# A change to a kernel

A Trainium2 kernel in raw Bass. Each change is traced through the code before it is run; then its result is given, and at the end why.

## The inputs

From the reference program:

~~~python
kernel_name = 'mk_dlrm_tower_d1_rec_r8_7f6306'
~~~

The reference program's inputs, by name, type and shape:

~~~text
r_dense_features: float32 [512, 128]
ids: int32 [512, 26]
tbl_0: float32 [125000, 128]
tbl_1: float32 [1000, 128]
tbl_2: float32 [12500, 128]
tbl_3: float32 [12500, 128]
tbl_4: float32 [12500, 128]
tbl_5: float32 [1250, 128]
tbl_6: float32 [1000, 128]
tbl_7: float32 [12500, 128]
tbl_8: float32 [12500, 128]
tbl_9: float32 [1250, 128]
tbl_10: float32 [12500, 128]
tbl_11: float32 [12500, 128]
tbl_12: float32 [1250, 128]
tbl_13: float32 [12500, 128]
tbl_14: float32 [1000, 128]
tbl_15: float32 [1250, 128]
tbl_16: float32 [1250, 128]
tbl_17: float32 [1250, 128]
tbl_18: float32 [1000, 128]
tbl_19: float32 [1000, 128]
tbl_20: float32 [1000, 128]
tbl_21: float32 [1000, 128]
tbl_22: float32 [1000, 128]
tbl_23: float32 [1250, 128]
tbl_24: float32 [1250, 128]
tbl_25: float32 [1250, 128]
W_top1: float32 [607, 512]
b_top1: float32 [512]
W_top2: float32 [512, 256]
b_top2: float32 [256]
W_top3: float32 [256, 1]
~~~

## The kernel

This version passes the check below.

~~~python
from contextlib import ExitStack
import concourse.bass as bass
from concourse import mybir
F32 = mybir.dt.float32
I32 = mybir.dt.int32
U32 = mybir.dt.uint32
F32R = mybir.dt.float32r
ALU = mybir.AluOpType
ACT = mybir.ActivationFunctionType
P = 128
B = 512
D = 128
F = 26
N = F + 1
TILES = B // P
H1, H2 = 512, 256
QUAD = 32
QUADS = P // QUAD
BLOCKS = P // QUADS
CHUNKS = 4
FIRST_R, LAST_R = 16, 20
REPEAT = LAST_R - FIRST_R + 1
ROWS = N + REPEAT
UNDER = [(0, 0, 4, 21, ROWS), (1, 0, 4, 16, ROWS), (2, 0, 2, 25, ROWS), (2, 2, 4, 10, ROWS), (3, 0, 4, 12, ROWS)]
OVER = [(0, 0, 4, 0, 21), (1, 0, 4, 4, 21), (2, 0, 2, 8, 21), (2, 2, 4, 21, 10), (3, 0, 4, 23, 10)]
TABLE_ROWS = [125000, 1000, 12500, 12500, 12500, 1250, 1000, 12500, 12500, 1250, 12500, 12500, 1250,
              12500, 1000, 1250, 1250, 1250, 1000, 1000, 1000, 1000, 1000, 1250, 1250, 1250]
LOOKED_UP = 11
TP = 125
SPREAD = 112
by_size = sorted(range(F), key=lambda f: TABLE_ROWS[f])
LOOKUPS = by_size[:LOOKED_UP]
GATHERED = by_size[LOOKED_UP:]
SLOT_TABLE = [None] + GATHERED + LOOKUPS
TURNED = 1 + len(GATHERED)
NBLK = [TABLE_ROWS[f] // TP for f in LOOKUPS]
MAX_BLOCKS = max(NBLK)
SIZES = sorted(set(NBLK))
RAW = 3
PARTS = 2
HOT = 16
BY_SCALAR = 2
PER_COMPARE = 4
SUMS = 4
FIRST_HOT = [sum(NBLK[:j]) for j in range(LOOKED_UP)]
BY_VECTOR = [n - BY_SCALAR for n in NBLK]
assert all(TABLE_ROWS[f] % TP == 0 for f in LOOKUPS)
PER_GROUP = 4
GROUPS = [list(range(a, a + PER_GROUP)) for a in range(0, TURNED, PER_GROUP)]
assert TURNED == FIRST_R
NG = len(GROUPS)
TURNS = [(t, g) for t in range(TILES) for g in range(NG)]
QUARTERS = H1 // P
HALVES = 2
HALF = BLOCKS // HALVES
PAIRS = P // 2
KEEP = 2
IDS_PARTS = [(0, 1), (1, 4), (4, LOOKED_UP)]
WEIGHTS_AFTER = 6
LOOK_TURNS = [(step, n) for n in range(LOOKED_UP) for step in ("look", "turn")]
TENSOR_STEPS = LOOK_TURNS + [
    ("products", 0), ("turn", 11), ("products", 1), ("turn", 12), ("layer1", 0), ("turn", 13), ("products", 2),
    ("layer2", 0), ("layer1", 1), ("turn", 14), ("layer3", 0), ("layer2", 1), ("turn", 15), ("products", 3),
    ("layer3", 1), ("layer1", 2), ("layer2", 2), ("layer1", 3), ("layer3", 2), ("layer2", 3), ("layer3", 3),
]
VECTOR_STEPS = [
    ("weights", 0), ("products", 0), ("turn", 11), ("products", 1), ("turn", 12), ("turn", 13), ("products", 2),
    ("turn", 14), ("layer3", 0), ("turn", 15), ("products", 3), ("layer3", 1), ("layer3", 2), ("layer3", 3),
]
SCALAR_STEPS = [
    ("products", 0), ("products", 1), ("layer1", 0), ("products", 2), ("layer2", 0), ("layer1", 1), ("layer2", 1),
    ("products", 3), ("layer1", 2), ("layer2", 2), ("layer1", 3), ("layer2", 3),
]
def product_rows():
    held = {}
    for k, c0, c1, m, rows in UNDER + OVER:
        for c in range(c0, c1):
            for n in range(rows):
                held[c, QUAD * k + n] = (n if n < N else n - N + FIRST_R, m + c - c0)
    where, seen = {}, set()
    for at, (n, m) in sorted(held.items()):
        if n != m and (min(n, m), max(n, m)) not in seen:
            seen.add((min(n, m), max(n, m)))
            where[at] = (n, m)
    assert len(seen) == N * (N - 1) // 2
    return where
def dlrm_tower(nc, dense, idx_rows, ids_look, tables, w1, w2, small, out):
    with ExitStack() as ctx:
        def sb(name, shape, dt=F32):
            return ctx.enter_context(nc.sbuf_tensor(name, shape, dt))
        def psum(name, shape):
            return ctx.enter_context(nc.psum_tensor(name, shape, F32))
        def sem(name):
            return ctx.enter_context(nc.semaphore(name))
        idx = sb("idx", [P, TILES, F], I32)
        dense_rows = sb("dense_rows", [P, TILES, D])
        vecs = sb("vecs", [P, KEEP, TURNED - 1, D])
        vecs_t = sb("vecs_t", [P, TILES, PAIRS, ROWS, 2])
        dense_t = sb("dense_t", [P, TILES, P])
        ident = sb("ident", [P, P])
        w1_sb = sb("w1_sb", [P, 2 + CHUNKS, H1])
        w2_sb = sb("w2_sb", [P, H1 // P, H2])
        small_sb = sb("small_sb", [P, 8])
        b1_col, b2_col, w3_col = small_sb[:, 0:4], small_sb[:, 4:6], small_sb[:, 6:8]
        prods = sb("prods", [P, 2, CHUNKS, P])
        h1 = sb("h1", [P, 2, H1 // P, P])
        h2 = sb("h2", [P, 2, H2 // P, P])
        ids_all = sb("ids_all", [P, LOOKED_UP, B], I32)
        row_of = sb("row_of", [P, len(SIZES), MAX_BLOCKS])
        table = sb("table", [P, RAW, MAX_BLOCKS, D])
        table_hi = sb("table_hi", [P, PARTS, MAX_BLOCKS, D], F32R)
        table_lo = sb("table_lo", [P, PARTS, MAX_BLOCKS, D], F32R)
        one_hot = sb("one_hot", [P, HOT, B], F32R)
        distance = sb("distance", [P, BY_SCALAR, B])
        one = sb("one", [P, 1])
        warm = sb("warm", [P, 1])
        y_sb = distance[0:1, 0, :]
        turned = [psum(f"turned{i}", [P, PER_GROUP, P]) for i in range(2)]
        gram = [psum(f"gram{i}", [P, HALVES, 512]) for i in range(2)]
        gram_cols = [g[:, :, 0:N * HALF].rearrange("p h (m b) -> p h m b", b=HALF) for g in gram]
        looked_up = [g[:, h, :] for h in range(HALVES) for g in gram]
        h1_ps = psum("h1_ps", [P, H1 // P, P])
        h2_ps = psum("h2_ps", [P, H1 // P, P])
        rows_ps = h2_ps[:, 2, 0:len(SIZES) * MAX_BLOCKS].rearrange("p (i c) -> p i c", c=MAX_BLOCKS)
        idx_in = sem("idx_in")
        dense_in = sem("dense_in")
        w_in = sem("w_in")
        ids_in = [sem(f"ids_in{i}") for i in range(len(IDS_PARTS))]
        table_in = [sem(f"table_in{i}") for i in range(RAW)]
        rows_ok = sem("rows_ok")
        hi_ok = sem("hi_ok")
        lo_ok = sem("lo_ok")
        rows_ps_ok = sem("rows_ps_ok")
        one_ok = sem("one_ok")
        hot_dve = sem("hot_dve")
        hot_act = sem("hot_act")
        distance_ok = sem("distance_ok")
        hot_used = sem("hot_used")
        look_out = sem("look_out")
        gathered = [[sem(f"gathered{t}_{g}") for g in range(NG)] for t in range(TILES)]
        ident_zero = sem("ident_zero")
        ident_ok = sem("ident_ok")
        w_dense_ok = sem("w_dense_ok")
        turned_ok = sem("turned_ok")
        slots_act = sem("slots_act")
        slots_dve = sem("slots_dve")
        gram_ok = sem("gram_ok")
        prods_dve = sem("prods_dve")
        prods_act = sem("prods_act")
        h1_ok = sem("h1_ok")
        h1_out = sem("h1_out")
        h2_ok = sem("h2_ok")
        h2_out = sem("h2_out")
        y_ok = sem("y_ok")
        y_out = sem("y_out")
        stored = sem("stored")
        BY_ENGINE = (QUADS // 2) * (len(UNDER) + len(OVER))
        def looked(j):
            return FIRST_HOT[j] + NBLK[j]
        def outs(first, n):
            return sum(2 if i % NG == 0 else 1 for i in range(first, n + 1))
        def turn_is_out(engine, n):
            if n < LOOKED_UP:
                engine.wait_ge(slots_act, outs(0, n))
            else:
                engine.wait_ge(slots_dve, outs(LOOKED_UP, n))
        def load_table(engine, j):
            f = LOOKUPS[j]
            rows = tables[f].rearrange("(p c) d -> p c d", p=TP)
            if j >= RAW:
                engine.wait_ge(lo_ok, j - RAW + 1)
            for a, b in [(0, SPREAD), (SPREAD, TP)]:
                engine.dma_start(table[a:b, j % RAW, 0:NBLK[j], :], rows[a:b]).then_inc(table_in[j % RAW], 16)
        def copy_slots(engine, copy, done, n):
            t, g = TURNS[n]
            engine.wait_ge(turned_ok, n + 1)
            slots = GROUPS[g]
            src = turned[n % 2][:].rearrange("d s (r x) -> d s r x", x=2)
            if g == 0:
                copy(dense_t[:, t, :], turned[n % 2][:, 0, :]).then_inc(done, 1)
            copy(vecs_t[:, t, :, slots[0]:slots[-1] + 1, :].rearrange("d r s x -> d s r x"),
                 src[:, 0:len(slots)]).then_inc(done, 1)
        def copy_products(engine, copy, done, t, quads):
            engine.wait_ge(gram_ok, t + 1)
            if t >= 2:
                engine.wait_ge(h1_ok, t - 1)
            def move(q, k, c0, c1, m, rows):
                src = gram_cols[t % 2][QUAD * q:QUAD * q + rows, :, m:m + c1 - c0, :]
                dst = prods[QUAD * k:QUAD * k + rows, t % 2, c0:c1, QUAD * q:QUAD * (q + 1)]
                return copy(dst.rearrange("p c (h b) -> p c h b", h=HALVES), src.rearrange("p h c b -> p c h b"))
            for q in quads:
                for part in UNDER:
                    move(q, *part).then_inc(done, 1)
            for i, q in enumerate(quads):
                for n, part in enumerate(OVER):
                    engine.wait_ge(done, BY_ENGINE * t + len(UNDER) * i + n + 1)
                    move(q, *part).then_inc(done, 1)
        block = ctx.enter_context(nc.Block())
        @block.sync
        def _(sp):
            def load_ids(i):
                a, b = IDS_PARTS[i]
                sp.dma_start(ids_all[:, a:b, :].rearrange("p j b -> p (j b)"),
                             ids_look[0:1, a * B:b * B].to_broadcast([P, (b - a) * B])).then_inc(ids_in[i], 16)
            sp.dma_start(idx[:], idx_rows).then_inc(idx_in, 16)
            load_ids(0)
            sp.dma_start(dense_rows[:], dense).then_inc(dense_in, 16)
            load_table(sp, 1)
            load_ids(1)
            load_table(sp, 2)
            load_ids(2)
            for j in range(3, LOOKED_UP):
                load_table(sp, j)
                if j == WEIGHTS_AFTER:
                    sp.dma_start(w1_sb[:], w1).then_inc(w_in, 16)
                    sp.dma_start(w2_sb[:], w2).then_inc(w_in, 16)
                    sp.dma_start(small_sb[:], small).then_inc(w_in, 16)
            sp.wait_ge(y_out, TILES)
            sp.dma_start(out.rearrange("b o -> o b"), y_sb).then_inc(stored, 16)
            sp.wait_ge(stored, 16)
        @block.gpsimd
        def _(pool):
            def gather(t, g):
                if t >= KEEP:
                    pool.wait_ge(turned_ok, NG * (t - KEEP) + g + 1)
                for s in GROUPS[g]:
                    if s:
                        f = SLOT_TABLE[s]
                        nc.gpsimd.indirect_dma_start(
                            out=vecs[:, t % KEEP, s - 1, :], out_offset=None, in_=tables[f],
                            in_offset=bass.IndirectOffsetOnAxis(
                                ap=idx[:, t, f:f + 1].bitcast(U32), axis=0),
                        ).then_inc(gathered[t][g], 16)
            for i, nb in enumerate(SIZES):
                nc.gpsimd.iota(row_of[:, i, 0:nb], pattern=[[1, nb]], base=0, channel_multiplier=nb,
                               allow_small_or_imprecise_dtypes=True).then_inc(rows_ok, 1)
            nc.gpsimd.memset(ident[:], 0.0).then_inc(ident_zero, 1)
            pool.wait_ge(ident_zero, 1)
            nc.gpsimd.affine_select(out=ident[:], in_=ident[:], compare_op=ALU.not_equal, fill=1.0, base=0,
                                    pattern=[[-1, P]], channel_multiplier=1).then_inc(ident_ok, 1)
            pool.wait_ge(idx_in, 16)
            for t, g in TURNS:
                gather(t, g)
        @block.tensor
        def _(pe):
            def mlp1(t):
                pe.wait_ge(prods_dve, BY_ENGINE * (t + 1))
                pe.wait_ge(prods_act, BY_ENGINE * (t + 1))
                if t == 0:
                    pe.wait_ge(w_in, 48)
                    pe.wait_ge(w_dense_ok, 1)
                if t >= 1:
                    pe.wait_ge(h1_out, QUARTERS * t)
                for o in range(QUARTERS):
                    cols = slice(o * P, (o + 1) * P)
                    nc.tensor.matmul(h1_ps[:, o, :], w1_sb[:, 0, cols], dense_t[:, t, :], start=True, stop=False)
                    for c in range(CHUNKS):
                        mm = nc.tensor.matmul(h1_ps[:, o, :], w1_sb[:, 2 + c, cols], prods[:, t % 2, c, :],
                                              start=False, stop=(c == CHUNKS - 1))
                mm.then_inc(h1_ok, 1)
            def mlp2(t):
                pe.wait_ge(h1_out, QUARTERS * (t + 1))
                if t >= 1:
                    pe.wait_ge(y_out, t)
                for o in range(H2 // P):
                    for c in range(H1 // P):
                        mm = nc.tensor.matmul(h2_ps[:, o, :], w2_sb[:, c, o * P:(o + 1) * P], h1[:, t % 2, c, :],
                                              start=(c == 0), stop=(c == H1 // P - 1))
                mm.then_inc(h2_ok, 1)
            def mlp3(t):
                pe.wait_ge(h2_out, 2 * (t + 1))
                for c in range(H2 // P):
                    mm = nc.tensor.matmul(h2_ps[0:1, 3, :], w3_col[:, c:c + 1], h2[:, t % 2, c, :],
                                          start=(c == 0), stop=(c == H2 // P - 1))
                mm.then_inc(y_ok, 1)
            def turn(n):
                t, g = TURNS[n]
                slots = GROUPS[g]
                if n == 0:
                    pe.wait_ge(ident_ok, 1)
                    pe.wait_ge(dense_in, 16)
                pe.wait_ge(gathered[t][g], 16 * sum(s > 0 for s in slots))
                if n >= 2:
                    turn_is_out(pe, n - 2)
                for i, s in enumerate(slots):
                    mm = nc.tensor.transpose(turned[n % 2][:, i, :],
                                             vecs[:, t % KEEP, s - 1, :] if s else dense_rows[:, t, :], ident[:])
                mm.then_inc(turned_ok, 1)
            def look_up(j):
                if j >= SUMS:
                    pe.wait_ge(look_out, j - SUMS + 1)
                pe.wait_ge(hi_ok, j + 1)
                for c in range(NBLK[j]):
                    k = FIRST_HOT[j] + c
                    if c < BY_VECTOR[j]:
                        pe.wait_ge(hot_dve, sum(BY_VECTOR[:j]) + c + 1)
                    else:
                        pe.wait_ge(hot_act, BY_SCALAR * j + c - BY_VECTOR[j] + 1)
                    nc.tensor.matmul(looked_up[j % SUMS], table_hi[0:TP, j % PARTS, c, :], one_hot[0:TP, k % HOT, :],
                                     start=(c == 0), stop=False)
                pe.wait_ge(lo_ok, j + 1)
                for c in range(NBLK[j]):
                    k = FIRST_HOT[j] + c
                    nc.tensor.matmul(looked_up[j % SUMS], table_lo[0:TP, j % PARTS, c, :], one_hot[0:TP, k % HOT, :],
                                     start=False, stop=(c == NBLK[j] - 1)).then_inc(hot_used, 1)
            def products(t):
                turn_is_out(pe, min(NG * (t + 1), LOOKED_UP) - 1)
                turn_is_out(pe, NG * (t + 1) - 1)
                if t == 0:
                    pe.wait_ge(look_out, LOOKED_UP)
                if t >= 2:
                    pe.wait_ge(prods_dve, BY_ENGINE * (t - 1))
                    pe.wait_ge(prods_act, BY_ENGINE * (t - 1))
                for blk in range(BLOCKS):
                    for q in range(QUADS):
                        r = QUAD * q + blk
                        x = vecs_t[:, t, r // 2, :, r % 2]
                        mm = nc.tensor.matmul(
                            gram_cols[t % 2][QUAD * q:QUAD * q + ROWS, blk // HALF, :, blk % HALF],
                            x[:, 0:ROWS], x[:, 0:N], start=True, stop=True)
                mm.then_inc(gram_ok, 1)
            for step, i in TENSOR_STEPS:
                if step == "turn":
                    turn(i)
                elif step == "look":
                    look_up(i)
                elif step == "products":
                    products(i)
                elif step == "layer1":
                    mlp1(i)
                elif step == "layer2":
                    mlp2(i)
                else:
                    mlp3(i)
        @block.vector
        def _(dve):
            def copy_y(t):
                dve.wait_ge(y_ok, t + 1)
                nc.vector.tensor_copy(y_sb[:, t * P:(t + 1) * P], h2_ps[0:1, 3, :]).then_inc(y_out, 1)
            def make_one_hot(j):
                for i, (a, b) in enumerate(IDS_PARTS):
                    if j == a:
                        dve.wait_ge(ids_in[i], 16)
                c = 0
                while c < BY_VECTOR[j]:
                    k = FIRST_HOT[j] + c
                    n = min(PER_COMPARE, BY_VECTOR[j] - c, HOT - k % HOT)
                    if k + n > HOT:
                        dve.wait_ge(hot_used, k + n - HOT)
                    nc.vector.tensor_tensor(
                        one_hot[0:TP, k % HOT:k % HOT + n, :], ids_all[0:TP, j:j + 1, :].to_broadcast([TP, n, B]),
                        rows_ps[0:TP, SIZES.index(NBLK[j]), c:c + n].unsqueeze(2).to_broadcast([TP, n, B]),
                        ALU.is_equal).then_inc(hot_dve, n)
                    c += n
            def split_table(j):
                dve.wait_ge(hi_ok, j + 1)
                if j >= PARTS:
                    dve.wait_ge(hot_used, looked(j - PARTS))
                nc.vector.tensor_tensor(table_lo[0:TP, j % PARTS, 0:NBLK[j], :], table[0:TP, j % RAW, 0:NBLK[j], :],
                                        table_hi[0:TP, j % PARTS, 0:NBLK[j], :].bitcast(F32),
                                        ALU.subtract).then_inc(lo_ok, 1)
            nc.vector.memset(one[:], 1.0).then_inc(one_ok, 1)
            dve.wait_ge(rows_ok, len(SIZES))
            for i, nb in enumerate(SIZES):
                nc.vector.tensor_copy(rows_ps[0:TP, i, 0:nb], row_of[0:TP, i, 0:nb]).then_inc(rows_ps_ok, 1)
            dve.wait_ge(rows_ps_ok, len(SIZES))
            for j in range(LOOKED_UP):
                make_one_hot(j)
                split_table(j)
            for step, i in VECTOR_STEPS:
                if step == "turn":
                    copy_slots(dve, nc.vector.tensor_copy, slots_dve, i)
                elif step == "products":
                    copy_products(dve, nc.vector.tensor_copy, prods_dve, i, [0, 1])
                elif step == "weights":
                    dve.wait_ge(w_in, 48)
                    nc.vector.tensor_tensor(w1_sb[:, 0, :], w1_sb[:, 0, :], w1_sb[:, 1, :], ALU.add)\
                        .then_inc(w_dense_ok, 1)
                else:
                    copy_y(i)
        @block.scalar
        def _(act):
            def relu1(t):
                if t == 0:
                    act.wait_ge(w_in, 48)
                if t >= 2:
                    act.wait_ge(h2_ok, t - 1)
                act.wait_ge(h1_ok, t + 1)
                for o in range(H1 // P):
                    nc.scalar.activation(h1[:, t % 2, o, :], h1_ps[:, o, :], ACT.Relu,
                                         bias=b1_col[:, o:o + 1]).then_inc(h1_out, 1)
            def relu2(t):
                if t >= 2:
                    act.wait_ge(y_ok, t - 1)
                act.wait_ge(h2_ok, t + 1)
                for o in range(H2 // P):
                    nc.scalar.activation(h2[:, t % 2, o, :], h2_ps[:, o, :], ACT.Relu,
                                         bias=b2_col[:, o:o + 1]).then_inc(h2_out, 1)
            def table_hi_part(j):
                act.wait_ge(table_in[j % RAW], 32 * (j // RAW + 1))
                if j >= PARTS:
                    act.wait_ge(hot_used, looked(j - PARTS))
                nc.scalar.copy(table_hi[0:TP, j % PARTS, 0:NBLK[j], :], table[0:TP, j % RAW, 0:NBLK[j], :])\
                    .then_inc(hi_ok, 1)
            def slots_of_lookup(j):
                act.wait_ge(hot_used, looked(j))
                s = TURNED + j
                again = s + N - FIRST_R if s <= LAST_R else s
                slots = vecs_t[:, :, :, s:again + 1:N - FIRST_R, :].rearrange("p t r s x -> p s (t r) x")
                sums = looked_up[j % SUMS].rearrange("p (s r x) -> p s r x", s=1, x=2)
                nc.scalar.copy(slots, sums.to_broadcast(slots.shape)).then_inc(look_out, 1)
            def make_one_hot_blocks(j):
                if j == 0:
                    act.wait_ge(rows_ok, len(SIZES))
                for i, (a, b) in enumerate(IDS_PARTS):
                    if j == a:
                        act.wait_ge(ids_in[i], 16)
                for i in range(BY_SCALAR):
                    c = BY_VECTOR[j] + i
                    if j:
                        act.wait_ge(hot_act, BY_SCALAR * (j - 1) + i + 1)
                    at = row_of[0:TP, SIZES.index(NBLK[j]), c:c + 1]
                    nc.scalar.activation(distance[0:TP, i, :], ids_all[0:TP, j, :], ACT.Square, bias=at,
                                         scale=-1.0).then_inc(distance_ok, 1)
                for i in range(BY_SCALAR):
                    k = FIRST_HOT[j] + BY_VECTOR[j] + i
                    act.wait_ge(distance_ok, BY_SCALAR * j + i + 1)
                    if k >= HOT:
                        act.wait_ge(hot_used, k - HOT + 1)
                    nc.scalar.activation(one_hot[0:TP, k % HOT, :], distance[0:TP, i, :], ACT.Relu, bias=one[0:TP],
                                         scale=-1.0).then_inc(hot_act, 1)
            act.wait_ge(one_ok, 1)
            nc.scalar.activation(warm[:], one[:], ACT.Relu)
            load_table(act, 0)
            make_one_hot_blocks(0)
            for j in range(PARTS):
                table_hi_part(j)
            make_one_hot_blocks(1)
            for j in range(LOOKED_UP):
                slots_of_lookup(j)
                if j + PARTS < LOOKED_UP:
                    table_hi_part(j + PARTS)
                    make_one_hot_blocks(j + PARTS)
                copy_slots(act, nc.scalar.copy, slots_act, j)
            for step, t in SCALAR_STEPS:
                if step == "products":
                    copy_products(act, nc.scalar.copy, prods_act, t, [2, 3])
                elif step == "layer1":
                    relu1(t)
                else:
                    relu2(t)
def kernel(**inputs):
    import numpy as np
    import concourse.bacc as bacc
    from concourse.bass_utils import run_bass_kernel_spmd
    nc = bacc.Bacc("TRN2", target_bir_lowering=False, num_devices=1)
    arrays = {}
    def given(name, a):
        a = np.ascontiguousarray(a)
        arrays[name] = a
        return nc.dram_tensor(name, a.shape, mybir.dt.from_np(a.dtype), kind="ExternalInput").ap()
    w = np.asarray(inputs["W_top1"])
    w1 = np.zeros((P, 2 + CHUNKS, H1), w.dtype)
    w1[:, 0] = w[0:D]
    w1[:, 1] = w[w.shape[0] - D:]
    number = {}
    for n in range(N):
        for m in range(n + 1, N):
            number[n, m] = len(number)
    feature = [0] + [1 + f for f in SLOT_TABLE[1:]]
    for (c, p), pair in product_rows().items():
        w1[p, 2 + c] = w[D + number[tuple(sorted(feature[s] for s in pair))]]
    w2 = np.asarray(inputs["W_top2"]).reshape(H1 // P, P, H2).transpose(1, 0, 2)
    cols = [np.asarray(inputs[k]).reshape(-1, P).T for k in ("b_top1", "b_top2", "W_top3")]
    ids = np.asarray(inputs["ids"])
    dense = given("dense", np.asarray(inputs["r_dense_features"]).reshape(TILES, P, D).transpose(1, 0, 2))
    idx_rows = given("idx_rows", ids.reshape(TILES, P, F).transpose(1, 0, 2))
    ids_look = given("ids_look", ids.T[LOOKUPS].reshape(1, LOOKED_UP * B))
    tables = [given(f"tbl_{f}", inputs[f"tbl_{f}"]) for f in range(F)]
    w1 = given("w1", w1)
    w2 = given("w2", w2)
    small = given("small", np.concatenate(cols, axis=1))
    out = nc.dram_tensor("y", (B, 1), F32, kind="ExternalOutput").ap()
    dlrm_tower(nc, dense, idx_rows, ids_look, tables, w1, w2, small, out)
    r = run_bass_kernel_spmd(nc, [arrays], core_ids=[0])
    return r.results[0]["y"]
~~~

## The check

Each version is built for the chip and then run in the instruction-level simulator with its race detector on. The run must end, and the outputs must be finite and agree with the reference within bounds. A version can fail by a data race, a semaphore race, a deadlock, NaN or inf, wrong values, a read of memory that it has not written, or a refusal by the build. The simulator fills memory that was never written with NaN and refuses most reads of bytes that still belong to an earlier tile. The race detector takes semaphore waits and drains, with what follows from them, as order. Queue order serves between TensorE's matmuls and transposes, except in the row-tile case below; on another engine it does not order a compute instruction's write after an earlier compute instruction's read, whatever the distance. It also counts as data races, when nothing orders them, two engines on one PSUM bank and 32-partition quadrant, reads included; two matmuls from different row tiles of one tiling mode into one bank and quadrant; and two Pool instructions in which different Q7 cores both read or both write the same 16 partitions, the cores being counted from each operand's start partition. A wait on an engine's compute instruction covers its earlier compute instructions. Most reads of SBUF or PSUM bytes last written under another tensor's name are refused, padding included.

## Change 1, to the kernel above

~~~diff
--- before.py
+++ after.py
@@ -55,7 +55,6 @@
 HALF = BLOCKS // HALVES
 PAIRS = P // 2
 KEEP = 2
-IDS_PARTS = [(0, 1), (1, 4), (4, LOOKED_UP)]
 WEIGHTS_AFTER = 6
 LOOK_TURNS = [(step, n) for n in range(LOOKED_UP) for step in ("look", "turn")]
 TENSOR_STEPS = LOOK_TURNS + [
@@ -105,7 +104,9 @@
         prods = sb("prods", [P, 2, CHUNKS, P])
         h1 = sb("h1", [P, 2, H1 // P, P])
         h2 = sb("h2", [P, 2, H2 // P, P])
-        ids_all = sb("ids_all", [P, LOOKED_UP, B], I32)
+        ids_int = sb("ids_int", [LOOKED_UP, B], I32)
+        ids_f = sb("ids_f", [LOOKED_UP, B], F32R)
+        spread = sb("spread", [LOOKED_UP, LOOKED_UP, P], F32R)
         row_of = sb("row_of", [P, len(SIZES), MAX_BLOCKS])
         table = sb("table", [P, RAW, MAX_BLOCKS, D])
         table_hi = sb("table_hi", [P, PARTS, MAX_BLOCKS, D], F32R)
@@ -121,16 +122,18 @@
         looked_up = [g[:, h, :] for h in range(HALVES) for g in gram]
         h1_ps = psum("h1_ps", [P, H1 // P, P])
         h2_ps = psum("h2_ps", [P, H1 // P, P])
-        rows_ps = h2_ps[:, 2, 0:len(SIZES) * MAX_BLOCKS].rearrange("p (i c) -> p i c", c=MAX_BLOCKS)
+        ids_ps = [ps[:].rearrange("p o r -> p (o r)") for ps in (h1_ps, h2_ps)]
         idx_in = sem("idx_in")
         dense_in = sem("dense_in")
         w_in = sem("w_in")
-        ids_in = [sem(f"ids_in{i}") for i in range(len(IDS_PARTS))]
+        ids_in = sem("ids_in")
+        ids_f_ok = sem("ids_f_ok")
+        spread_ok = sem("spread_ok")
+        ids_ok = sem("ids_ok")
         table_in = [sem(f"table_in{i}") for i in range(RAW)]
         rows_ok = sem("rows_ok")
         hi_ok = sem("hi_ok")
         lo_ok = sem("lo_ok")
-        rows_ps_ok = sem("rows_ps_ok")
         one_ok = sem("one_ok")
         hot_dve = sem("hot_dve")
         hot_act = sem("hot_act")
@@ -198,17 +201,11 @@
         block = ctx.enter_context(nc.Block())
         @block.sync
         def _(sp):
-            def load_ids(i):
-                a, b = IDS_PARTS[i]
-                sp.dma_start(ids_all[:, a:b, :].rearrange("p j b -> p (j b)"),
-                             ids_look[0:1, a * B:b * B].to_broadcast([P, (b - a) * B])).then_inc(ids_in[i], 16)
             sp.dma_start(idx[:], idx_rows).then_inc(idx_in, 16)
-            load_ids(0)
+            sp.dma_start(ids_int[:], ids_look).then_inc(ids_in, 16)
+            load_table(sp, 1)
             sp.dma_start(dense_rows[:], dense).then_inc(dense_in, 16)
-            load_table(sp, 1)
-            load_ids(1)
             load_table(sp, 2)
-            load_ids(2)
             for j in range(3, LOOKED_UP):
                 load_table(sp, j)
                 if j == WEIGHTS_AFTER:
@@ -286,6 +283,11 @@
                     mm = nc.tensor.transpose(turned[n % 2][:, i, :],
                                              vecs[:, t % KEEP, s - 1, :] if s else dense_rows[:, t, :], ident[:])
                 mm.then_inc(turned_ok, 1)
+            def spread_ids(j):
+                if j >= 2:
+                    pe.wait_ge(hot_dve, sum(BY_VECTOR[:j - 1]))
+                    pe.wait_ge(distance_ok, BY_SCALAR * (j - 1))
+                nc.tensor.matmul(ids_ps[j % 2], spread[:, j, :], ids_f[:], start=True, stop=True).then_inc(ids_ok, 1)
             def look_up(j):
                 if j >= SUMS:
                     pe.wait_ge(look_out, j - SUMS + 1)
@@ -298,6 +300,8 @@
                         pe.wait_ge(hot_act, BY_SCALAR * j + c - BY_VECTOR[j] + 1)
                     nc.tensor.matmul(looked_up[j % SUMS], table_hi[0:TP, j % PARTS, c, :], one_hot[0:TP, k % HOT, :],
                                      start=(c == 0), stop=False)
+                if j + 2 < LOOKED_UP:
+                    spread_ids(j + 2)
                 pe.wait_ge(lo_ok, j + 1)
                 for c in range(NBLK[j]):
                     k = FIRST_HOT[j] + c
@@ -319,6 +323,10 @@
                             gram_cols[t % 2][QUAD * q:QUAD * q + ROWS, blk // HALF, :, blk % HALF],
                             x[:, 0:ROWS], x[:, 0:N], start=True, stop=True)
                 mm.then_inc(gram_ok, 1)
+            pe.wait_ge(spread_ok, 1)
+            pe.wait_ge(ids_f_ok, 1)
+            for j in range(2):
+                spread_ids(j)
             for step, i in TENSOR_STEPS:
                 if step == "turn":
                     turn(i)
@@ -338,9 +346,7 @@
                 dve.wait_ge(y_ok, t + 1)
                 nc.vector.tensor_copy(y_sb[:, t * P:(t + 1) * P], h2_ps[0:1, 3, :]).then_inc(y_out, 1)
             def make_one_hot(j):
-                for i, (a, b) in enumerate(IDS_PARTS):
-                    if j == a:
-                        dve.wait_ge(ids_in[i], 16)
+                dve.wait_ge(ids_ok, j + 1)
                 c = 0
                 while c < BY_VECTOR[j]:
                     k = FIRST_HOT[j] + c
@@ -348,8 +354,9 @@
                     if k + n > HOT:
                         dve.wait_ge(hot_used, k + n - HOT)
                     nc.vector.tensor_tensor(
-                        one_hot[0:TP, k % HOT:k % HOT + n, :], ids_all[0:TP, j:j + 1, :].to_broadcast([TP, n, B]),
-                        rows_ps[0:TP, SIZES.index(NBLK[j]), c:c + n].unsqueeze(2).to_broadcast([TP, n, B]),
+                        one_hot[0:TP, k % HOT:k % HOT + n, :],
+                        ids_ps[j % 2][0:TP, :].unsqueeze(1).to_broadcast([TP, n, B]),
+                        row_of[0:TP, SIZES.index(NBLK[j]), c:c + n].unsqueeze(2).to_broadcast([TP, n, B]),
                         ALU.is_equal).then_inc(hot_dve, n)
                     c += n
             def split_table(j):
@@ -360,10 +367,10 @@
                                         table_hi[0:TP, j % PARTS, 0:NBLK[j], :].bitcast(F32),
                                         ALU.subtract).then_inc(lo_ok, 1)
             nc.vector.memset(one[:], 1.0).then_inc(one_ok, 1)
+            dve.wait_ge(ident_ok, 1)
+            nc.vector.tensor_copy(spread[:], ident[0:LOOKED_UP, 0:LOOKED_UP].unsqueeze(2).to_broadcast(spread.shape))\
+                .then_inc(spread_ok, 1)
             dve.wait_ge(rows_ok, len(SIZES))
-            for i, nb in enumerate(SIZES):
-                nc.vector.tensor_copy(rows_ps[0:TP, i, 0:nb], row_of[0:TP, i, 0:nb]).then_inc(rows_ps_ok, 1)
-            dve.wait_ge(rows_ps_ok, len(SIZES))
             for j in range(LOOKED_UP):
                 make_one_hot(j)
                 split_table(j)
@@ -412,15 +419,13 @@
             def make_one_hot_blocks(j):
                 if j == 0:
                     act.wait_ge(rows_ok, len(SIZES))
-                for i, (a, b) in enumerate(IDS_PARTS):
-                    if j == a:
-                        act.wait_ge(ids_in[i], 16)
+                act.wait_ge(ids_ok, j + 1)
                 for i in range(BY_SCALAR):
                     c = BY_VECTOR[j] + i
                     if j:
                         act.wait_ge(hot_act, BY_SCALAR * (j - 1) + i + 1)
                     at = row_of[0:TP, SIZES.index(NBLK[j]), c:c + 1]
-                    nc.scalar.activation(distance[0:TP, i, :], ids_all[0:TP, j, :], ACT.Square, bias=at,
+                    nc.scalar.activation(distance[0:TP, i, :], ids_ps[j % 2][0:TP, :], ACT.Square, bias=at,
                                          scale=-1.0).then_inc(distance_ok, 1)
                 for i in range(BY_SCALAR):
                     k = FIRST_HOT[j] + BY_VECTOR[j] + i
@@ -432,10 +437,11 @@
             act.wait_ge(one_ok, 1)
             nc.scalar.activation(warm[:], one[:], ACT.Relu)
             load_table(act, 0)
-            make_one_hot_blocks(0)
+            act.wait_ge(ids_in, 16)
+            nc.scalar.copy(ids_f[:], ids_int[:]).then_inc(ids_f_ok, 1)
             for j in range(PARTS):
                 table_hi_part(j)
-            make_one_hot_blocks(1)
+                make_one_hot_blocks(j)
             for j in range(LOOKED_UP):
                 slots_of_lookup(j)
                 if j + PARTS < LOOKED_UP:
@@ -475,7 +481,7 @@
     ids = np.asarray(inputs["ids"])
     dense = given("dense", np.asarray(inputs["r_dense_features"]).reshape(TILES, P, D).transpose(1, 0, 2))
     idx_rows = given("idx_rows", ids.reshape(TILES, P, F).transpose(1, 0, 2))
-    ids_look = given("ids_look", ids.T[LOOKUPS].reshape(1, LOOKED_UP * B))
+    ids_look = given("ids_look", ids.T[LOOKUPS])
     tables = [given(f"tbl_{f}", inputs[f"tbl_{f}"]) for f in range(F)]
     w1 = given("w1", w1)
     w2 = given("w2", w2)
~~~

### Trace

1. The diff, hunk by hunk.
 - `IDS_PARTS` is removed.
 - `ids_all` (128 partitions) becomes `ids_int` [11, 512] I32, `ids_f` [11, 512] F32R and `spread` [11, 11, 128] F32R.
 - `rows_ps` in `h2_ps` is removed. `ids_ps` names `h1_ps` and `h2_ps` flattened to [128, 512]. Semaphores `ids_in` (now single), `ids_f_ok`, `spread_ok` and `ids_ok` come in; `rows_ps_ok` goes.
 - SP loads `ids_int` once, and `load_table(sp, 1)` moves ahead of the dense load.
 - TensorE gains `spread_ids(j)`, called for j = 0, 1 at the start and for j+2 inside `look_up(j)`.
 - VectorE compares `ids_ps[j % 2]` with `row_of`, and builds `spread` from `ident`.
 - ScalarE squares `ids_ps[j % 2]`, casts `ids_int` to `ids_f`, and interleaves `table_hi_part(j)` with `make_one_hot_blocks(j)`.
 - The host gives `ids_look` as [11, 512].

2. Sizes. There are eight tables of 1000 rows and nine of 1250, so the first eleven by size are eight with `NBLK` 8 and three with `NBLK` 10. `BY_VECTOR` is 6 for j = 0..7 and 8 for j = 8..10. `FIRST_HOT` starts 0, 8, 16, and `HOT` is 16. SBUF shrinks: 22528 bytes per partition leave, and 2048 + 2048 + 5632 come in. PSUM stays at 2 + 4 + 1 + 1 = 8 banks, because `ids_ps` is only a view.

3. Are the new operands legal? `nc.tensor.matmul(ids_ps[j % 2], spread[:, j, :], ids_f[:], ...)` contracts 11 partitions, with 128 stationary columns and 512 moving columns: one 2 KiB bank. Both operands are F32R and start at partition 0. The VectorE compare has one PSUM input and one SBUF input, within the Trainium skill's PSUM limit of one tensor input from PSUM per VectorE instruction. The activation reads PSUM and writes SBUF. `row_of[0:TP, ..., c:c + 1]` as bias is unchanged. No refusal is visible here.

4. Who writes the new bytes first? `ids_int` comes by DMA under `ids_in`; ScalarE has `act.wait_ge(ids_in, 16)` before `nc.scalar.copy(ids_f[:], ids_int[:])`. `spread` is written after `dve.wait_ge(ident_ok, 1)`, from all of `ident[0:11, 0:11]`. TensorE waits on `spread_ok` and `ids_f_ok` before its first `spread_ids`. Row i of `spread[:, j, :]` is 1 only for i = j, so the product is row j of the ids on all 128 partitions. The ids are below 1250, small integers, and each sum has one nonzero term. Reads before writes close.

5. Can the new waits hang? ScalarE: load 0, ids cast, `table_hi_part(0)` (its own load, 32), `make_one_hot_blocks(0)` with `ids_ok >= 1`. TensorE produces `ids_ok` 1 and 2 before any look-up. The blocks at j = 1 use slots k = 14, 15, below 16, so no `hot_used` wait is met. In `look_up(0)` the hi matmuls wait `hot_dve` 6 and `hot_act` 2; then `spread_ids(2)` waits `hot_dve >= 6` and `distance_ok >= 2`, already implied. In the middle, `look_up(5)` issues `spread_ids(7)` with `hot_dve >= 36` and `distance_ok >= 12`, again implied by its own hi matmuls. Last, `look_up(8)` issues `spread_ids(10)`, waiting 56 and 18, and its hi matmuls waited `hot_dve` 48 + 8 = 56. `slots_of_lookup(0)` waits `hot_used` 8, which follows `spread_ids(2)`, so ScalarE's wait for `ids_ok` 3 is met. VectorE's `make_one_hot(2)` has k = 16, n = 4: `hot_used >= 4`, from `look_up(0)`. No cycle.

6. Is the overwrite of a bank safe? `spread_ids(2)` writes the `h1_ps` bank that `spread_ids(0)` filled. It waits for all six of VectorE's blocks and both ScalarE squares of j = 0. That closes TensorE against both readers. `mlp1(0)` writes `h1_ps` after all look-ups, whose hi matmuls waited for every compare and every `hot_act`, and each `hot_act` instruction followed its `distance_ok` wait. `mlp2(0)` on `h2_ps` is later still. These close too.

7. What about the two readers against each other? VectorE, j = 0: `dve.wait_ge(ids_ok, j + 1)`, then two compares (n = 4, then n = 2) reading `ids_ps[0][0:125]`, the `h1_ps` bank, quadrants 0 to 3. ScalarE, j = 0: `act.wait_ge(ids_ok, j + 1)`, then two `ACT.Square` activations reading `ids_ps[j % 2][0:TP, :]`: the same bank, the same four quadrants. Both start from the same TensorE increment. The Trainium skill's PSUM page says that any two engines on one bank and quadrant collide, ScalarE read with VectorE read included, and that colliding readers mostly get wrong data.

8. Does some other wait order them? For VectorE to follow ScalarE it must wait on something after the squares, such as `distance_ok`, `hot_act`, or `hot_used`, since TensorE's `look_up` waits on `hot_act`. Before the j = 0 compares VectorE waits only on `ident_ok`, `rows_ok` and `ids_ok`; k + n is at most 6, so `dve.wait_ge(hot_used, ...)` is not reached. For ScalarE to follow VectorE it must wait on something after the compares, such as `hot_dve`, `lo_ok`, or something TensorE raises after them. Before the j = 0 squares it waits on `one_ok`, `ids_in`, `table_in[0]`, `rows_ok` and `ids_ok`; `one_ok` and the `spread_ok` behind `ids_ok` both precede the compares in VectorE's stream. None orders the two readings.

9. Is j = 0 an isolated case? For j = 1, both sides wait `ids_ok >= 2` and read the `h2_ps` bank. VectorE's first compare there takes k = 8..11 with no `hot_used` wait, and its second takes k = 12, 13. It does pass `hi_ok >= 1` in `split_table(0)`, but that increment precedes ScalarE's j = 0 squares. ScalarE's `table_hi_part(1)` waits only on its table, so no edge separates the j = 1 readings either. In the earlier code the ids lived in SBUF in `ids_all`, and only `rows_ps` lay in PSUM, read by VectorE alone. The collision is therefore new.

10. Other places. `row_of` in SBUF is read by both engines after `rows_ok`, which is only read sharing of SBUF. The `distance` rewrite is still behind `hot_act`. Moving `load_table(sp, 1)` ahead of dense alters no semaphore. `ids_ok` is raised only by TensorE, in queue order.

11. Weighing. Legality, first writes, values and waits all close. The finding is the pair of step 7: VectorE's `is_equal` and ScalarE's `ACT.Square` on the `h1_ps` bank at j = 0, unordered on every schedule and repeated at j = 1. The detector counts reads by two engines on one bank and quadrant, so a data race should be reported at the first one-hot blocks. The forecast is a PSUM bank conflict.

Verdict before the run: it fails with a data race (chance of passing: 4 in 100).

### Result

The version failed with a data race.

~~~text
PsumBankConflict: PSUM bank conflict (core 0): DVE READ(h1_ps) and the earlier Activation READ(h1_ps) both use PSUM bank 6, partitions 0-31, and nothing orders them: the earlier instruction is Activation instruction #7 and engine DVE is only synchronized with Activation instructions through #4.
Prior Instruction I-1646 : ACT Activation out=[dt.float32@distance_set+512:[[1024, 125], [1, 512]]] in=[dt.float32@h1_ps_set:[[512, 125], [1, 512]], dt.float32@row_of_set+7:[[20, 125], [1, 1]], -1, 0] func=ActivationFunctionType.Square  update:S[distance_ok]++1
Current Instruction I-1403 : DVE TensorTensor out=[dt.float32r@one_hot_set:[[8192, 125], [1, 2048]]] in=[dt.float32@h1_ps_set:[[512, 125], [0, 4], [1, 512]], dt.float32@row_of_set:[[20, 125], [1, 4], [0, 512]]] op=AluOpType.is_equal  update:S[hot_dve]+=4
~~~

## Trying a fix

Steps 7 to 9 found this: ScalarE's `Square` (Activation I-1646) and VectorE's `is_equal` (DVE I-1403) read `h1_ps`, bank 6, partitions 0-31, with DVE synchronized only through Activation #4, not #7. Making every `make_one_hot(j)` await `distance_ok` also cures the `h2_ps` readings.

~~~diff
--- before.py
+++ after.py
@@ -348,4 +348,5 @@
             def make_one_hot(j):
                 dve.wait_ge(ids_ok, j + 1)
+                dve.wait_ge(distance_ok, BY_SCALAR * (j + 1))
                 c = 0
                 while c < BY_VECTOR[j]:
~~~

VectorE now compares only after both squares of the same j. A later square on that bank follows `spread_ids(j + 2)`, which waits for those compares. The new risk is a deadlock, yet squares j need at most `look_up(j - 2)`, whose one-hot blocks and `split_table(j - 2)` precede the new wait. The squares also precede the `hot_used` waits of their own `Relu` blocks. A hidden second fault is the main remaining doubt. Chance of passing: 88 in 100.

The patched version passed the check.

The run confirms that the added wait closes the reported pair and that no deadlock or second fault follows; the patched version was not run on a chip. It is a cure for even and odd j alike, since one line covers both the `h1_ps` and the `h2_ps` bank. It gives up the overlap of VectorE's compares with ScalarE's squares of the same j. TensorE's spreading of the ids stays whole, and no other place needs mending.

## Why change 1 failed

The rule is the check's: two engines on one PSUM bank and quadrant need an order between them, reads included. Before the change the ids lay in SBUF in `ids_all`, where two readers may share bytes, and VectorE alone read `rows_ps` in PSUM.

A chip could be harmed too: the Trainium skill's PSUM page measured ScalarE-read against VectorE-read on one bank and quadrant raising `PSUM_COLLISION`, with wrong data for the readers. Overlap in this kernel on a chip was not run.

The trace in hindsight. The forecast was right. Step 7 found the pair and step 8 decided it, by listing every wait before the j = 0 compares and squares and finding no edge either way; both hold. Recounted: eight tables of 8 blocks and three of 10, `BY_VECTOR` 6 and 8, `hot_dve` 36 after j = 5 and 56 after j = 8, `distance_ok` 12 and 18, 22528 bytes removed. The j = 1 conflict in step 9 follows from the code but was not reported, as the run stopped at the first; the patched version orders it too. The build accepted the failing version, as step 3 expected. The patched version keeps the lines of steps 4 to 6 and passed, which agrees with what they closed on values, waits and overwrites.

To carry over. When a change leaves two engines using one PSUM bank and 32-partition quadrant, at the same bytes or at different ones, look for an order between those two, readers included, and not only between each reader and the writer.
